# A change to a kernel

A Trainium2 kernel in raw Bass for eight cores. Each change is traced through the code before it is run; then its result is given, and at the end why.

## The inputs

From the reference program:

~~~python
kernel_name = 'mk_dlrm_tower_d1_rec_r8_bd1ec0'
~~~

The reference program's inputs, by name, type and shape, before any split over the cores:

~~~text
dense_ctx: float32 [512, 16]
ids: int32 [512, 39]
tbl_0: float32 [125000, 16]
tbl_1: float32 [1000, 16]
tbl_2: float32 [125000, 16]
tbl_3: float32 [12500, 16]
tbl_4: float32 [12500, 16]
tbl_5: float32 [1250, 16]
tbl_6: float32 [1000, 16]
tbl_7: float32 [1000, 16]
tbl_8: float32 [12500, 16]
tbl_9: float32 [1250, 16]
tbl_10: float32 [125000, 16]
tbl_11: float32 [1250, 16]
tbl_12: float32 [125000, 16]
tbl_13: float32 [1250, 16]
tbl_14: float32 [1250, 16]
tbl_15: float32 [1000, 16]
tbl_16: float32 [125000, 16]
tbl_17: float32 [12500, 16]
tbl_18: float32 [12500, 16]
tbl_19: float32 [125000, 16]
tbl_20: float32 [1000, 16]
tbl_21: float32 [125000, 16]
tbl_22: float32 [1250, 16]
tbl_23: float32 [1250, 16]
tbl_24: float32 [1250, 16]
tbl_25: float32 [125000, 16]
tbl_26: float32 [125000, 16]
tbl_27: float32 [12500, 16]
tbl_28: float32 [1000, 16]
tbl_29: float32 [1000, 16]
tbl_30: float32 [1250, 16]
tbl_31: float32 [125000, 16]
tbl_32: float32 [1250, 16]
tbl_33: float32 [1000, 16]
tbl_34: float32 [1250, 16]
tbl_35: float32 [12500, 16]
tbl_36: float32 [1000, 16]
tbl_37: float32 [12500, 16]
tbl_38: float32 [12500, 16]
W_top1: float32 [272, 512]
b_top1: float32 [512]
W_top2: float32 [512, 256]
b_top2: float32 [256]
W_top3: float32 [256, 1]
L0_rec_w0: float32 [39, 39, 128]
L0_rec_w1: float32 [39, 64, 128]
L0_rec_w2: float32 [39, 64, 128]
L0_rec_b0: float32 [128]
L0_rec_b1: float32 [128]
L0_rec_b2: float32 [128]
~~~

## The kernel

This version passes the check below. Lines that stand in the diff are not repeated here, as marked.

~~~python
from collections import namedtuple
from contextlib import ExitStack
import numpy as np
import concourse.bass as bass
from concourse import mybir
F32 = mybir.dt.float32
F32R = mybir.dt.float32r
I32 = mybir.dt.int32
ALU = mybir.AluOpType
ACT = mybir.ActivationFunctionType
AX_X = mybir.AxisListType.X
CORES = 8
BATCH = 512
ROWS = BATCH // CORES
FIELDS = 39
DIM = 16
MAPS = 128
HALF = MAPS // 2
DENSE = 16
HID1, HID2 = 512, 256
P = 128
CHUNK_ROWS = 16
CHUNKS = ROWS // CHUNK_ROWS
COLS = CHUNK_ROWS * DIM
# ... lines 25 to 38 stand in the diff
UNITS = L12_TILES // UNIT
# ... lines 40 to 50 stand in the diff
Unit = namedtuple("Unit", "layer chunk g tiles low")
# ... lines 52 to 62 stand in the diff
SPLITS = [i for i, u in enumerate(ORDER) if u.low != "W"]
PAIRS = [i for i, u in enumerate(ORDER) if u.layer > 0 and u.g == LAST]
# ... lines 65 to 100 stand in the diff
            return ctx.enter_context(nc.sbuf_tensor(name, shape, dt))
        def bank(name):
# ... lines 103 to 113 stand in the diff
        w_whole = {k: sb(f"w{k}_whole", [P, len(WHOLE_TILES), MAPS]) for k in (1, 2)}
        w_hi = {k: sb(f"w{k}_hi", [P, len(SPLIT_TILES), MAPS], F32R) for k in (1, 2)}
        w_lo = {k: sb(f"w{k}_lo", [P, len(SPLIT_TILES), MAPS], F32R) for k in (1, 2)}
# ... lines 117 to 122 stand in the diff
        lows = sb("lows", [P, PART_SLOTS, UNIT, COLS], F32R)
        pair_parts = sb("pair_parts", [P, PAIR_SLOTS, COLS], F32R)
        direct2 = sb("direct2", [P, 2, COLS])
        feats = sb("feats", [P, 2, ROWS])
        y_sb = sb("y_sb", [1, ROWS])
        direct01 = x_rep
        def room(chunk, tile, rows, inner, count):
            tiles = -(-inner * count // COLS)
# ... lines 131 to 160 stand in the diff
        tower_in = sem("tower_in")
        rows_known = sem("rows_known")
        gathers_done = [sem(f"gathers_done{c}") for c in range(CHUNKS)]
        last_gathers_done = [sem(f"last_gathers_done{c}") for c in range(CHUNKS)]
        w0_added = sem("w0_added")
        w_hi_ready = {k: sem(f"w{k}_hi_ready") for k in range(3)}
        w_lo_ready = {k: sem(f"w{k}_lo_ready") for k in range(3)}
        x_stored = [sem(f"x_stored{c}") for c in range(CHUNKS)]
# ... lines 169 to 177 stand in the diff
        units_used = sem("units_used")
        xk_ready = [sem(f"xk_ready{c}") for c in range(CHUNKS)]
        z_out = [sem(f"z_out{b}") for b in range(Z_BANKS)]
        direct01_out = [sem(f"direct01_out{c}") for c in range(CHUNKS)]
        direct2_out = sem("direct2_out")
        direct01_summed = sem("direct01_summed")
        direct2_summed = sem("direct2_summed")
        tower_mm = sem("tower_mm")
        hid_ready = {"act": sem("hid_ready_act"), "dve": sem("hid_ready_dve")}
        y_ready = sem("y_ready")
        stored = sem("stored")
        block = ctx.enter_context(nc.Block())
        def first_of(loads, g):
            return max(g0 for g0, _ in loads if g0 <= g)
        def rows_of(i):
            return R0 if ORDER[i].layer == 0 else P
        def his_until(i):
            return SPLITS.index(i) + 1
        def lows_until(i):
            return sum(ORDER[j].low == ORDER[i].low for j in SPLITS if j <= i)
        def product_of(i):
            return products[0:rows_of(i), i % PRODUCT_SLOTS, 0:len(ORDER[i].tiles), :]
        def part_of(parts, i):
            return parts[0:rows_of(i), FULL_SPLITS.index(i) % PART_SLOTS, 0:len(ORDER[i].tiles), :]
        def paired(i):
# ... lines 203 to 208 stand in the diff
                u, lo = products[HALF:P, i % PRODUCT_SLOTS, UNIT - 1, :], hi
            else:
                u, hi, lo = product_of(i), part_of(highs, i), part_of(lows, i)
            return engine.tensor_tensor(lo, u, hi.bitcast(F32), ALU.subtract)
# ... lines 213 to 234 stand in the diff
                sp.dma_start(x_spread[:, c, PAIRED_TILE, :],
                             x_rows[c, FIELDS - 1, :].partition_broadcast(P)).then_inc(x_last_in[c], 16)
            def fill(c):
                sp.wait_ge(x_seeded[c], 2 * 16)
                for q0, q1 in FILLS[c]:
                    t0, t1 = q0 * UNIT, min(q1 * UNIT, PAIRED_TILE)
                    for a in range(1, SEED):
                        sp.dma_start(x_spread[a:P:SEED, c, t0:t1, :], x_spread[0:P:SEED, c, t0:t1, :]
# ... lines 243 to 278 stand in the diff
            sp.dma_start(wt1_sb, w_top1[0:2 * P, :].rearrange("(a p) m -> p a m", p=P)).then_inc(tower_in, 16)
            sp.dma_start(wt1d_sb, w_top1[2 * P:2 * P + DENSE, :]).then_inc(tower_in, 16)
            sp.dma_start(wt2_sb, w_top2.rearrange("(a p) m -> p a m", p=P)).then_inc(tower_in, 16)
            sp.dma_start(dense_sb[:, :], dense_t).then_inc(tower_in, 16)
            sp.wait_ge(y_ready, 1)
            sp.dma_start(out, y_sb[:, :]).then_inc(stored, 16)
            sp.wait_ge(stored, 16)
        @block.gpsimd
        def _(pool):
            pool.wait_ge(rows_known, 1)
            for c in range(CHUNKS):
                for i in range(SLOTS):
                    n, done = (P, gathers_done[c]) if i < SLOTS - 1 else (LAST_ROWS, last_gathers_done[c])
                    nc.gpsimd.indirect_dma_start(
                        out=gathered[0:n, c, i, :], out_offset=None, in_=tables,
                        in_offset=bass.IndirectOffsetOnAxis(
                            ap=rows_sb[0:n, c * SLOTS + i:c * SLOTS + i + 1], axis=0),
                    ).then_inc(done, 16)
            for i in SPLITS:
                if ORDER[i].low == "P":
                    pool.wait_ge(his_made, his_until(i))
                    if paired(i):
                        for c in range(CHUNKS):
                            pool.wait_ge(gathers_done[c], 16 * (SLOTS - 1))
                            pool.wait_ge(last_gathers_done[c], 16)
                    if lows_until(i) > 1:
                        pool.wait_ge(low_made["P"], lows_until(i) - 1)
                    low_part(nc.gpsimd, i).then_inc(low_made["P"], 1)
        @block.scalar
        def _(act):
            def store_x(c):
                def store(row, i0, i1, n):
                    rows = x_dram[c, row * CHUNK_ROWS:row * CHUNK_ROWS + (i1 - i0) * n, :]
                    act.dma_start(rows.rearrange("(i p) d -> p i d", p=n), gathered[0:n, c, i0:i1, :]
# ... lines 313 to 339 stand in the diff
                        act.wait_ge(direct2_summed, c - 1)
# ... lines 341 to 368 stand in the diff
                    act.wait_ge(w0_added, 1)
                    nc.scalar.activation(w0_hi[:, :, :], w0_sb[:, :, :], ACT.Copy).then_inc(w_hi_ready[0], 1)
                if u.low != "W":
                    high_part(i)
                for layer, c in outs.get(i, ()):
                    stage_out(layer, c)
            for k in range(0, len(HIDDEN), 2):
                hidden, hid_bank, bias = HIDDEN[k]
                act.wait_ge(tower_mm, k + 1)
                nc.scalar.activation(hidden, hid_bank, ACT.Relu, bias=bias).then_inc(hid_ready["act"], 1)
            act.wait_ge(tower_mm, HID1 // P + HID2 // P + 1)
# ... lines 380 to 385 stand in the diff
                                        ALU.subtract).then_inc(w_lo_ready[k], 1)
            def multiply(i):
                layer, c, g, tiles, _ = ORDER[i]
# ... lines 389 to 411 stand in the diff
                dve.wait_ge(his_made, his_until(i))
                low_part(nc.vector, i).then_inc(low_made["V"], 1)
            def sum01(c):
                for layer in range(2):
                    dve.wait_ge(z_out[Z_BANK[layer, c]], reads_before((layer, c)) + 3)
                nc.vector.tensor_reduce(feats[:, 0, c * CHUNK_ROWS:(c + 1) * CHUNK_ROWS],
                                        direct01[:, c, :].rearrange("p (b d) -> p b d", d=DIM), AX_X, ALU.add
                                        ).then_inc(direct01_summed, 1)
            def sum2(c):
                dve.wait_ge(z_out[Z_BANK[2, c]], reads_before((2, c)) + 1)
# ... lines 422 to 439 stand in the diff
                    split_low(2, w_raw[2], w_lo[2], w_hi[2])
                if i == W0_SPLIT_BEFORE:
                    split_low(0, w0_sb[:, :, :], w0_lo, w0_hi)
                multiply(i)
                while waiting and waiting[0] <= i - LOW_AFTER:
                    lower(waiting.pop(0))
                if u.low == "V":
                    waiting.append(i)
                for summed, c in sums.get(i, ()):
                    summed(c)
            for i in waiting:
                lower(i)
            sum2(CHUNKS - 1)
            for k in range(1, len(HIDDEN), 2):
                hidden, hid_bank, bias = HIDDEN[k]
                dve.wait_ge(tower_mm, k + 1)
# ... lines 456 to 466 stand in the diff
                    pe.wait_ge(products_made, i + 1)
                    for k, t in enumerate(tiles):
# ... lines 469 to 475 stand in the diff
                        s = t if layer == 0 else SPLIT_TILES.index(t)
                        hi, lo = (w0_hi, w0_lo) if layer == 0 else (w_hi[layer], w_lo[layer])
# ... lines 478 to 500 stand in the diff
                    pe.wait_ge(w_whole_in[u.layer], 16)
                if u.layer > 0 and u.chunk == 0 and u.g == 1:
                    pe.wait_ge(w_lo_ready[u.layer], 1)
                if i == TOWER_BEFORE:
                    pe.wait_ge(tower_in, 4 * 16)
# ... lines 506 to 517 stand in the diff
            for a in range(HID1 // P):
                pe.wait_ge(hid_ready["act" if a % 2 == 0 else "dve"], a // 2 + 1)
                for m in range(HID2 // P):
                    mm = nc.tensor.matmul(hid2_banks[m], wt2_sb[:, a, m * P:(m + 1) * P], hid1[:, a, :],
                                          start=(a == 0), stop=(a == HID1 // P - 1))
                    if a == HID1 // P - 1:
                        mm.then_inc(tower_mm, 1)
            for m in range(HID2 // P):
                k = HID1 // P + m
                pe.wait_ge(hid_ready["act" if k % 2 == 0 else "dve"], k // 2 + 1)
                mm = nc.tensor.matmul(y_bank[0:1, :], small_sb[:, W_TOP3 + m:W_TOP3 + m + 1], hid2[:, m, :],
                                      start=(m == 0), stop=(m == HID2 // P - 1))
            mm.then_inc(tower_mm, 1)
def kernel(**inputs):
    import concourse.bacc as bacc
    from concourse.bass_utils import run_bass_kernel_spmd
    def arr(name):
        return np.ascontiguousarray(inputs[name])
    tables = [arr(f"tbl_{f}") for f in range(FIELDS)]
    starts = np.cumsum([0] + [t.shape[0] for t in tables[:-1]]).astype(np.int32)
    ids = arr("ids").astype(np.int32)
    padded = np.zeros((CORES, CHUNKS, CHUNK_ROWS, SLOTS * SLOT_FIELDS), np.int32)
    padded[..., :FIELDS] = ids.reshape(CORES, CHUNKS, CHUNK_ROWS, FIELDS)
    ids_laid = padded.reshape(CORES, CHUNKS, CHUNK_ROWS, SLOTS, SLOT_FIELDS).transpose(0, 4, 2, 1, 3).reshape(
        CORES, P, CHUNKS * SLOTS)
    bases = np.zeros(SLOTS * SLOT_FIELDS, np.int32)
    bases[:FIELDS] = starts
# ... lines 545 to 571 stand in the diff
        "w_top2": arr("W_top2"),
    }
    dense = arr("dense_ctx").reshape(CORES, ROWS, DENSE)
    feeds = [dict(shared,
# ... lines 576 to 582 stand in the diff
    interaction_tower(nc, *args)
    r = run_bass_kernel_spmd(nc, [{f"in_{k}": feed[k] for k in names} for feed in feeds],
                             core_ids=list(range(CORES)))
    return np.concatenate([r.results[core]["out_y"].reshape(ROWS, 1) for core in range(CORES)], axis=0)
~~~

## The check

Each version is built for the chip and then run in the instruction-level simulator with its race detector on. The run must end, and the outputs must be finite and agree with the reference within bounds. A version can fail by a data race, a semaphore race, a deadlock, NaN or inf, wrong values, a read of memory that it has not written, or a refusal by the build. The simulator fills memory that was never written with NaN and refuses most reads of bytes that still belong to an earlier tile. The race detector takes semaphore waits and drains, with what follows from them, as order. Queue order serves between TensorE's matmuls and transposes, except in the row-tile case below; on another engine it does not order a compute instruction's write after an earlier compute instruction's read, whatever the distance. It also counts as data races, when nothing orders them, two engines on one PSUM bank and 32-partition quadrant, reads included; two matmuls from different row tiles of one tiling mode into one bank and quadrant; and two Pool instructions in which different Q7 cores both read or both write the same 16 partitions, the cores being counted from each operand's start partition. A wait on an engine's compute instruction covers its earlier compute instructions. Most reads of SBUF or PSUM bytes last written under another tensor's name are refused, padding included.

## Change 1, to the kernel above

~~~diff
--- before.py
+++ after.py
@@ -25,14 +25,13 @@
 SLOT_FIELDS = P // CHUNK_ROWS
 SLOTS = -(-FIELDS // SLOT_FIELDS)
 LAST_ROWS = (FIELDS - SLOT_FIELDS * (SLOTS - 1)) * CHUNK_ROWS
-AGAIN_SLOTS = 3
-CIRCLE = FIELDS + AGAIN_SLOTS * SLOT_FIELDS
 REP = 3
-STEP = P // REP
-R0 = REP * STEP
+R0 = REP * FIELDS
 SHIFTS = (FIELDS + 1) // 2
 L0_TILES = -(-SHIFTS // REP)
-assert REP * L0_TILES - 1 + STEP <= CIRCLE
+CIRCLE = R0 + REP * (L0_TILES - 1)
+LOW_ROW = P // 2
+HL = LOW_ROW + FIELDS
 L12_TILES = -(-FIELDS // 2)
 PAIRED_TILE = L12_TILES - 1
 UNIT = 4
@@ -40,11 +39,8 @@
 L0_UNIT = 2
 L0_UNITS = -(-L0_TILES // L0_UNIT)
 LAST = UNITS - 1
-LOWS = {
-    (0, 0): "WWWW", (0, 1): "WWWW", (0, 2): "PPPP", (0, 3): "PPPP",
-    (1, 0): "WVVVV", (1, 1): "WVVPV", (1, 2): "WPPPP", (1, 3): "WPPPP",
-    (2, 0): "WPPPP", (2, 1): "WPPPP", (2, 2): "WPPPP", (2, 3): "WPPPV",
-}
+LOWS = {(0, 0): "WWWW", (0, 1): "WWWW", (0, 2): "WPWW", (0, 3): "PWWV", (1, 0): "WPVVP", (1, 1): "WPPPP",
+        (1, 2): "WVPPP", (1, 3): "WPVPP", (2, 0): "WVVPP", (2, 1): "WPPPP", (2, 2): "WVPPP", (2, 3): "WPVVV"}
 SPLIT_TILES = list(range(UNIT, UNIT * LAST)) + [PAIRED_TILE]
 WHOLE_TILES = list(range(UNIT)) + list(range(UNIT * LAST, PAIRED_TILE))
 STORED_TILES = SPLIT_TILES + WHOLE_TILES
@@ -52,11 +48,10 @@
 def unit(layer, chunk, g):
     size, n = (L0_UNIT, L0_TILES) if layer == 0 else (UNIT, L12_TILES)
     return Unit(layer, chunk, g, list(range(size * g, min(size * (g + 1), n))), LOWS[layer, chunk][g])
-SEQUENCE = ("00:0 00:1 00:2 00:3 10:0 10:1 10:2 10:3 01:0 01:1 10:4 01:2 01:3 "
-            "11:0 02:0 20:0 02:1 11:1 02:2 20:1 02:3 11:2 20:2 11:3 20:3 11:4 20:4 "
-            "12:0 03:0 21:0 03:1 12:1 03:2 21:1 03:3 12:2 21:2 12:3 21:3 12:4 21:4 "
-            "13:0 13:1 22:0 13:2 13:3 22:1 13:4 22:2 22:3 22:4 "
-            "23:0 23:1 23:2 23:3 23:4")
+SEQUENCE = ("00:0 00:1 00:2 00:3 10:0 10:1 01:0 10:2 10:3 01:1 01:2 01:3 10:4 02:0 02:1 11:0 "
+            "11:1 11:2 20:0 02:2 02:3 20:1 11:3 11:4 20:2 20:3 20:4 03:0 21:0 21:1 03:1 21:2 "
+            "12:0 12:1 12:2 03:2 03:3 12:3 12:4 21:3 13:0 13:1 22:0 13:2 13:3 13:4 22:1 22:2 "
+            "21:4 22:3 22:4 23:0 23:1 23:2 23:3 23:4")
 ORDER = [unit(int(s[0]), int(s[1]), int(s[3])) for s in SEQUENCE.split()]
 PLACE = {(u.layer, u.chunk, u.g): i for i, u in enumerate(ORDER)}
 assert len(PLACE) == len(ORDER) == CHUNKS * (L0_UNITS + 2 * UNITS)
@@ -65,36 +60,50 @@
 FULL_SPLITS = [i for i in SPLITS if i not in PAIRS]
 STAGE_END = {(layer, c): max(PLACE[u.layer, u.chunk, u.g] for u in ORDER if (u.layer, u.chunk) == (layer, c))
              for layer in range(3) for c in range(CHUNKS)}
+SECOND_AFTER, USED = [], {}
+waiting = []
+for i, u in enumerate(ORDER):
+    late = list(waiting)
+    waiting = [i] if u.low != "W" else []
+    if waiting and STAGE_END[u.layer, u.chunk] == i:
+        late, waiting = late + waiting, []
+    SECOND_AFTER.append(late)
+    for j in ([i] if u.low == "W" else []) + late:
+        USED[j] = len(USED) + 1
+assert not waiting
 L0_ORDER = [i for i, u in enumerate(ORDER) if u.layer == 0]
-Z_BANK = {(0, 0): 0, (1, 0): 1, (0, 1): 2, (1, 1): 3, (0, 2): 0, (2, 0): 1, (1, 2): 0, (0, 3): 2, (2, 1): 1,
-          (1, 3): 2, (2, 2): 3, (2, 3): 1}
-Z_BANKS = 4
+Z_BANK = {(0, 0): 0, (1, 0): 1, (0, 1): 2, (0, 2): 0, (1, 1): 2, (2, 0): 1, (0, 3): 0, (2, 1): 2, (1, 2): 1,
+          (1, 3): 0, (2, 2): 1, (2, 3): 0}
+Z_BANKS = 3
+XK_BANKS = 3
 STAGES = sorted(Z_BANK, key=lambda s: PLACE[s[0], s[1], 0])
 def reads_of(layer):
     return 1 if layer == 2 else 3
 def reads_before(stage):
     return sum(reads_of(s[0]) for s in STAGES[:STAGES.index(stage)] if Z_BANK[s] == Z_BANK[stage])
-L0_LOADS = [[(0, 1), (1, L0_UNITS)]] + 3 * [[(0, L0_UNITS)]]
-FILLS = [[(1, 3), (3, UNITS)]] + 3 * [[(0, 2), (2, UNITS)]]
+DIRECT = 2
+FILLS = [[(2, 3), (3, UNITS)]] + 3 * [[(0, 2), (2, UNITS)]]
 SEED = 4
 PRODUCT_SLOTS = 6
 PART_SLOTS = 5
 PAIR_SLOTS = 2
 LOW_AFTER = 1
-STORE_BEFORE = {1: PLACE[0, 0, 3], 2: PLACE[0, 0, 3], 3: PLACE[1, 0, 3]}
-COPY_BEFORE = {1: PLACE[0, 1, 0], 2: PLACE[0, 2, 0], 3: PLACE[0, 3, 0]}
-OUT_LAG = {(0, 0): 0, (1, 0): 1, (0, 1): 0, (1, 1): 2, (0, 2): 1, (2, 0): 2, (1, 2): 2, (0, 3): 1, (2, 1): 2,
-           (1, 3): 2, (2, 2): 2, (2, 3): 0}
+STORE_BEFORE = {1: PLACE[0, 0, 0], 2: PLACE[1, 0, 0], 3: PLACE[0, 1, 2]}
+COPY_BEFORE = {1: PLACE[1, 0, 0], 2: PLACE[0, 1, 2], 3: PLACE[0, 2, 3]}
+SHIFT_BEFORE = {(1, 0): PLACE[1, 0, 0], (1, 1): PLACE[1, 0, 1], (1, 2): PLACE[1, 0, 3], (1, 3): PLACE[0, 1, 3], (2, 0): PLACE[1, 0, 4], (2, 1): PLACE[1, 0, 4], (2, 2): PLACE[1, 1, 0], (2, 3): PLACE[1, 1, 1], (3, 0): PLACE[2, 0, 2], (3, 1): PLACE[2, 1, 0], (3, 2): PLACE[2, 1, 1], (3, 3): PLACE[1, 2, 0]}
+OUT_LAG = {(0, 0): 0, (0, 1): 2, (0, 2): 2, (0, 3): 2, (1, 0): 2, (1, 1): 2, (1, 2): 2, (1, 3): 2, (2, 0): 3,
+           (2, 1): 1, (2, 2): 3, (2, 3): 0}
 W1_HIGH_BEFORE = PLACE[0, 0, 3]
-W1_SPLIT_BEFORE = PLACE[1, 0, 0]
-W2_SPLIT_BEFORE = PLACE[0, 1, 0]
-W0_SPLIT_BEFORE = PLACE[1, 1, 0]
-TOWER_BEFORE = PLACE[2, 3, 3]
+W1_SPLIT_BEFORE = PLACE[0, 0, 1]
+W2_SPLIT_BEFORE = PLACE[0, 1, 3]
+W0_SPLIT_BEFORE = PLACE[0, 1, 3]
+TOWER_BEFORE = PLACE[2, 2, 4]
 B_LAYERS, B_TOP1 = 0, 3
 B_TOP2 = B_TOP1 + HID1 // P
 W_TOP3 = B_TOP2 + HID2 // P
 SMALL = W_TOP3 + HID2 // P
-def interaction_tower(nc, tables, ids_bases, small, w0_parts, w1, w2, dense_t, w_top1, w_top2, out):
+CONSTS = CIRCLE + SMALL
+def interaction_tower(nc, tables, ids_bases, consts, w0_parts, w1, w2, dense_t, w_top1, w_top2, out):
     ctx = ExitStack()
     with ctx:
         def sb(name, shape, dt=F32):
@@ -103,11 +112,12 @@
             return ctx.enter_context(nc.psum_tensor(name, [P, 2, COLS], F32))
         def sem(name):
             return ctx.enter_context(nc.semaphore(name))
-        x_dram = nc.dram_tensor("x_dram", (CHUNKS, CIRCLE * CHUNK_ROWS, DIM), F32, kind="Internal").ap()
+        x_dram = nc.dram_tensor("x_dram", (CHUNKS, FIELDS * CHUNK_ROWS, DIM), F32, kind="Internal").ap()
         x_rows = x_dram.rearrange("c (f b) d -> c f (b d)", b=CHUNK_ROWS)
         ids_sb = sb("ids_sb", [P, 2, CHUNKS * SLOTS], I32)
         rows_sb = sb("rows_sb", [P, CHUNKS * SLOTS], I32)
-        small_sb = sb("small_sb", [P, SMALL])
+        consts_sb = sb("consts_sb", [P, CONSTS])
+        circle_r = sb("circle_r", [HL, CIRCLE], F32R)
         w0_sb = sb("w0_sb", [R0, L0_TILES, MAPS])
         w0_hi = sb("w0_hi", [R0, L0_TILES, MAPS], F32R)
         w0_lo = sb("w0_lo", [R0, L0_TILES, MAPS], F32R)
@@ -117,6 +127,8 @@
         dense_sb = sb("dense_sb", [DENSE, ROWS])
         gathered = sb("gathered", [P, CHUNKS, SLOTS, DIM])
         x_rep = sb("x_rep", [P, CHUNKS, COLS])
+        x_twice = sb("x_twice", [HL, CHUNKS, COLS])
+        x_hl = sb("x_hl", [HL, CHUNKS, COLS], F32R)
         x_spread = sb("x_spread", [P, CHUNKS, L12_TILES, COLS])
         products = sb("products", [P, PRODUCT_SLOTS, UNIT, COLS])
         highs = sb("highs", [P, PART_SLOTS, UNIT, COLS], F32R)
@@ -131,30 +143,29 @@
             return x_spread[0:rows, chunk, tile:tile + tiles, :].rearrange("p a n -> p (a n)")[
                 :, 0:inner * count].rearrange("p (j s) -> p j s", s=inner)
         w_raw = {1: room(2, 0, P, MAPS, len(SPLIT_TILES)), 2: room(2, 7, P, MAPS, len(SPLIT_TILES))}
-        w0_raw = room(3, 0, R0, MAPS, 2 * L0_TILES)
-        SHIFT_HOME = {0: 7, 1: 0, 2: 7}
-        shifted = [x_spread[:, 3, SHIFT_HOME[c]:SHIFT_HOME[c] + L0_TILES, :] for c in range(3)]
-        shifted.append(sb("shifted3", [P, L0_TILES, COLS])[:, :, :])
+        w0_raw = room(3, 0, P, MAPS, 2 * L0_TILES)
         wt1_sb = room(0, 0, P, HID1, 2)
         wt1d_sb = room(0, 4, DENSE, HID1, 1)[:, 0, :]
         wt2_sb = room(0, 6, P, HID2, HID1 // P)
-        xk = [bank(f"xk{c}") for c in range(CHUNKS)]
+        circle_raw = consts_sb[0:HL, 0:CIRCLE]
+        small_sb = consts_sb[:, CIRCLE:CONSTS]
+        xk_banks = [bank(f"xk{i}") for i in range(XK_BANKS)]
         z_banks = [bank(f"z{i}") for i in range(Z_BANKS)]
-        xk_of = [b[:, 0, :] for b in xk]
-        x_of = [b[:, 1, :] for b in xk]
+        shift_banks = [bank(f"shifted{i}") for i in range(2)]
+        xk = [xk_banks[c % XK_BANKS][:, 0, :] for c in range(CHUNKS)]
         z = {s: z_banks[b][:, 0, :] for s, b in Z_BANK.items()}
         tower_z = sorted((b for b in range(Z_BANKS) if b != Z_BANK[2, CHUNKS - 1]),
                          key=lambda b: max(STAGE_END[s] for s in STAGES if Z_BANK[s] == b))
-        hid1_banks = [b[:, 0, 0:ROWS] for b in xk[0:3]] + [z_banks[tower_z[0]][:, 0, 0:ROWS]]
-        hid2_banks = [z_banks[b][:, 0, 0:ROWS] for b in tower_z[1:]]
-        y_bank = xk[0][:, 1, 0:ROWS]
+        hid1_banks = [b[:, 0, 0:ROWS] for b in (shift_banks[0], shift_banks[1], xk_banks[1], z_banks[tower_z[0]])]
+        hid2_banks = [xk_banks[2][:, 0, 0:ROWS], z_banks[tower_z[1]][:, 0, 0:ROWS]]
+        y_bank = shift_banks[0][:, 1, 0:ROWS]
         hid1 = products[:, 0, 0:2, :].rearrange("p a n -> p (a n)")[:, 0:HID1 // P * ROWS].rearrange(
             "p (m b) -> p m b", b=ROWS)
         hid2 = products[:, 0, 2, 0:HID2 // P * ROWS].rearrange("p (m b) -> p m b", b=ROWS)
         HIDDEN = ([(hid1[:, m, :], hid1_banks[m], small_sb[:, B_TOP1 + m:B_TOP1 + m + 1]) for m in range(HID1 // P)]
                   + [(hid2[:, m, :], hid2_banks[m], small_sb[:, B_TOP2 + m:B_TOP2 + m + 1]) for m in range(HID2 // P)])
         ids_in = sem("ids_in")
-        small_in = sem("small_in")
+        consts_in = sem("consts_in")
         w0_in = sem("w0_in")
         w_split_in = {k: sem(f"w{k}_split_in") for k in (1, 2)}
         w_whole_in = {k: sem(f"w{k}_whole_in") for k in (1, 2)}
@@ -169,9 +180,13 @@
         x_spread_in = [[sem(f"x_spread_in{c}_{q}") for q in range(UNITS)] for c in range(CHUNKS)]
         x_seeded = [sem(f"x_seeded{c}") for c in range(CHUNKS)]
         x_last_in = [sem(f"x_last_in{c}") for c in range(CHUNKS)]
-        x_rep_ready = [sem(f"x_rep_ready{c}") for c in range(CHUNKS)]
+        circle_ready = sem("circle_ready")
+        x_cleared = sem("x_cleared")
+        x_twice_in = [sem(f"x_twice_in{c}") for c in range(CHUNKS)]
+        x_hi_made = sem("x_hi_made")
+        x_lo_made = sem("x_lo_made")
+        shift_made = sem("shift_made")
         x_rep_in = [sem(f"x_rep_in{c}") for c in range(CHUNKS)]
-        shifted_in = [[sem(f"shifted_in{c}_{g}") for g in range(L0_UNITS)] for c in range(CHUNKS)]
         products_made = sem("products_made")
         his_made = sem("his_made")
         low_made = {"V": sem("vector_lows"), "P": sem("pool_lows")}
@@ -203,6 +218,8 @@
             return i in PAIRS
         def pair_part(i):
             return pair_parts[:, PAIRS.index(i) % PAIR_SLOTS, :]
+        def shift_bank(c, g):
+            return shift_banks[(L0_UNITS * c + g) % 2]
         def low_part(engine, i):
             if paired(i):
                 hi = pair_part(i)[HALF:P, :]
@@ -213,22 +230,18 @@
         @block.sync
         def _(sp):
             sp.dma_start(ids_sb[:, :, :], ids_bases).then_inc(ids_in, 16)
+            sp.dma_start(consts_sb[:, :], consts).then_inc(consts_in, 16)
             sp.dma_start(w0_raw, w0_parts).then_inc(w0_in, 16)
-            sp.dma_start(small_sb[:, :], small).then_inc(small_in, 16)
             n = len(SPLIT_TILES)
             sp.dma_start(w_whole[1][:, :, :], w1[:, n:, :]).then_inc(w_whole_in[1], 16)
-            def load_rep(c):
-                rows = bass.AP(x_dram.tensor, c * CIRCLE * COLS, [[COLS, STEP], [0, REP], [1, COLS]])
+            def load_x(c):
+                for row in (0, LOW_ROW):
+                    sp.dma_start(x_twice[row:row + FIELDS, c, :], x_rows[c, :, :]).then_inc(x_twice_in[c], 16)
+                rows = bass.AP(x_dram.tensor, c * FIELDS * COLS, [[COLS, FIELDS], [0, REP], [1, COLS]])
                 sp.dma_start(x_rep[0:R0, c, :], rows).then_inc(x_rep_in[c], 16)
-            def load_shifted(c, g0, g1):
-                t0, t1 = g0 * L0_UNIT, min(g1 * L0_UNIT, L0_TILES)
-                rows = bass.AP(x_dram.tensor, (c * CIRCLE + t0) * COLS,
-                               [[COLS, STEP], [L0_TILES * COLS, REP], [1, (t1 - t0) * COLS]])
-                sp.dma_start(shifted[c][0:R0, t0:t1, :].rearrange("p t n -> p (t n)"), rows
-                             ).then_inc(shifted_in[c][g0], 16)
             def seed(c, t0):
                 for i in range(2):
-                    rows = bass.AP(x_dram.tensor, (c * CIRCLE + i * PAIRED_TILE + t0) * COLS,
+                    rows = bass.AP(x_dram.tensor, (c * FIELDS + i * PAIRED_TILE + t0) * COLS,
                                    [[0, HALF // SEED], [1, (PAIRED_TILE - t0) * COLS]])
                     sp.dma_start(x_spread[i * HALF:(i + 1) * HALF:SEED, c, t0:PAIRED_TILE, :].rearrange(
                         "p t n -> p (t n)"), rows).then_inc(x_seeded[c], 16)
@@ -243,36 +256,33 @@
                                      ).then_inc(x_spread_in[c][q0], 16)
             sp.wait_ge(gathers_done[0], 16 * (SLOTS - 1))
             sp.dma_start(w_raw[1], w1[:, 0:n, :]).then_inc(w_split_in[1], 16)
-            sp.wait_ge(x_stored[0], 3 * 16)
-            load_rep(0)
-            for g0, g1 in L0_LOADS[0]:
-                load_shifted(0, g0, g1)
-            for i in range(2):
-                rows = bass.AP(x_dram.tensor, i * PAIRED_TILE * COLS, [[0, HALF], [1, UNIT * COLS]])
-                sp.dma_start(x_spread[i * HALF:(i + 1) * HALF, 0, 0:UNIT, :].rearrange("p t n -> p (t n)"), rows
-                             ).then_inc(x_spread_in[0][0], 16)
-            seed(0, UNIT)
+            sp.wait_ge(x_cleared, 1)
+            sp.wait_ge(x_stored[0], 2 * 16)
+            load_x(0)
+            for g in range(DIRECT):
+                t0 = g * UNIT
+                for i in range(2):
+                    rows = bass.AP(x_dram.tensor, (i * PAIRED_TILE + t0) * COLS, [[0, HALF], [1, UNIT * COLS]])
+                    sp.dma_start(x_spread[i * HALF:(i + 1) * HALF, 0, t0:t0 + UNIT, :].rearrange("p t n -> p (t n)"),
+                                 rows).then_inc(x_spread_in[0][g], 16)
+                if g == 0:
+                    seed(0, DIRECT * UNIT)
             sp.dma_start(w_whole[2][:, :, :], w2[:, n:, :]).then_inc(w_whole_in[2], 16)
             fill(0)
-            sp.wait_ge(w0_added, 1)
-            sp.wait_ge(x_stored[1], 3 * 16)
-            load_rep(1)
-            load_shifted(1, 0, L0_UNITS)
+            sp.wait_ge(x_stored[1], 2 * 16)
+            load_x(1)
             sp.dma_start(w_raw[2], w2[:, 0:n, :]).then_inc(w_split_in[2], 16)
             seed(1, 0)
-            sp.wait_ge(products_made, STAGE_END[0, 0] + 1)
-            sp.wait_ge(x_stored[2], 3 * 16)
-            load_rep(2)
+            sp.wait_ge(x_stored[2], 2 * 16)
+            load_x(2)
             fill(1)
-            load_shifted(2, 0, L0_UNITS)
             sp.wait_ge(w_lo_ready[1], 1)
             sp.wait_ge(w_lo_ready[2], 1)
             seed(2, 0)
-            sp.wait_ge(x_stored[3], 3 * 16)
-            load_rep(3)
-            load_shifted(3, 0, L0_UNITS)
+            sp.wait_ge(x_stored[3], 2 * 16)
+            load_x(3)
             fill(2)
-            sp.wait_ge(products_made, max(STAGE_END[0, 1], STAGE_END[0, 2]) + 1)
+            sp.wait_ge(w0_added, 1)
             seed(3, 0)
             fill(3)
             sp.wait_ge(products_made, STAGE_END[2, 0] + 1)
@@ -313,27 +323,26 @@
                                   ).then_inc(x_stored[c], 16)
                 act.wait_ge(gathers_done[c], 16 * (SLOTS - 1))
                 store(0, 0, SLOTS - 1, P)
-                store(FIELDS, 0, AGAIN_SLOTS, P)
                 act.wait_ge(last_gathers_done[c], 16)
                 store(SLOT_FIELDS * (SLOTS - 1), SLOTS - 1, SLOTS, LAST_ROWS)
-            def copy_x(c):
-                act.wait_ge(x_rep_in[c], 16)
-                nc.scalar.activation(x_of[c][0:R0, :], x_rep[0:R0, c, :], ACT.Copy).then_inc(x_rep_ready[c], 1)
+            def split_x_high(c):
+                act.wait_ge(x_twice_in[c], 2 * 16)
+                nc.scalar.activation(x_hl[:, c, :], x_twice[:, c, :], ACT.Copy).then_inc(x_hi_made, 1)
             def high_part(i):
                 act.wait_ge(products_made, i + 1)
                 if paired(i):
                     n = PAIRS.index(i)
                     if n >= PAIR_SLOTS:
-                        act.wait_ge(units_used, PAIRS[n - PAIR_SLOTS] + 1)
+                        act.wait_ge(units_used, USED[PAIRS[n - PAIR_SLOTS]])
                     src, dst = products[:, i % PRODUCT_SLOTS, UNIT - 1, :], pair_part(i)
                 else:
                     n = FULL_SPLITS.index(i)
                     if n >= PART_SLOTS:
-                        act.wait_ge(units_used, FULL_SPLITS[n - PART_SLOTS] + 1)
+                        act.wait_ge(units_used, USED[FULL_SPLITS[n - PART_SLOTS]])
                     src, dst = product_of(i), part_of(highs, i)
                 nc.scalar.activation(dst, src, ACT.Copy).then_inc(his_made, 1)
             def stage_out(layer, c):
-                act.wait_ge(units_used, STAGE_END[layer, c] + 1)
+                act.wait_ge(units_used, USED[STAGE_END[layer, c]])
                 zc, read = z[layer, c], z_out[Z_BANK[layer, c]]
                 if layer == 2:
                     if c >= 2:
@@ -341,28 +350,31 @@
                     nc.scalar.activation(direct2[:, c % 2, :], zc, ACT.Relu, bias=small_sb[:, 2:3]).then_inc(read, 1)
                     return
                 bias = small_sb[0:HALF, layer:layer + 1]
+                if layer == 0 and c >= XK_BANKS:
+                    act.wait_ge(products_made, STAGE_END[2, c - XK_BANKS] + 1)
                 for half in (slice(0, HALF), slice(HALF, P)):
-                    nc.scalar.activation(xk_of[c][half, :], zc[0:HALF, :], ACT.Relu, bias=bias).then_inc(read, 1)
+                    nc.scalar.activation(xk[c][half, :], zc[0:HALF, :], ACT.Relu, bias=bias).then_inc(read, 1)
                 nc.scalar.activation(direct01[layer * HALF:(layer + 1) * HALF, c, :], zc[HALF:P, :], ACT.Relu,
                                      bias=small_sb[HALF:P, layer:layer + 1]).then_inc(read, 1)
             def split_high(k, raw, whole_in):
                 act.wait_ge(whole_in, 16)
                 nc.scalar.activation(w_hi[k][:, :, :], raw, ACT.Copy).then_inc(w_hi_ready[k], 1)
-            act.wait_ge(small_in, 16)
+            act.wait_ge(consts_in, 16)
+            nc.scalar.activation(circle_r[:, :], circle_raw, ACT.Copy).then_inc(circle_ready, 1)
             store_x(0)
-            copy_x(0)
+            split_x_high(0)
             outs = {}
             for stage, lag in OUT_LAG.items():
                 outs.setdefault(STAGE_END[stage] + lag, []).append(stage)
             for i, u in enumerate(ORDER):
+                if i == W1_HIGH_BEFORE:
+                    split_high(1, w_raw[1], w_split_in[1])
                 for c, at in STORE_BEFORE.items():
                     if at == i:
                         store_x(c)
                 for c, at in COPY_BEFORE.items():
                     if at == i:
-                        copy_x(c)
-                if i == W1_HIGH_BEFORE:
-                    split_high(1, w_raw[1], w_split_in[1])
+                        split_x_high(c)
                 if i == W2_SPLIT_BEFORE:
                     split_high(2, w_raw[2], w_split_in[2])
                 if i == W0_SPLIT_BEFORE:
@@ -380,6 +392,11 @@
             nc.scalar.activation(y_sb[:, :], y_bank[0:1, :], ACT.Copy).then_inc(y_ready, 1)
         @block.vector
         def _(dve):
+            def split_x_low(c):
+                dve.wait_ge(x_hi_made, c + 1)
+                hi = x_hl[LOW_ROW:HL, c, :]
+                nc.vector.tensor_tensor(hi, x_twice[LOW_ROW:HL, c, :], hi.bitcast(F32),
+                                        ALU.subtract).then_inc(x_lo_made, 1)
             def split_low(k, raw, lo, hi):
                 dve.wait_ge(w_hi_ready[k], 1)
                 nc.vector.tensor_tensor(lo[:, :, :], raw, hi[:, :, :].bitcast(F32),
@@ -389,23 +406,23 @@
                 if i >= PRODUCT_SLOTS:
                     before = i - PRODUCT_SLOTS
                     if ORDER[before].low == "W" or paired(before):
-                        dve.wait_ge(units_used, before + 1)
+                        dve.wait_ge(units_used, USED[before])
                     else:
                         dve.wait_ge(low_made[ORDER[before].low], lows_until(before))
                 n = rows_of(i)
                 if layer == 0:
-                    dve.wait_ge(x_rep_ready[c], 1)
-                    dve.wait_ge(shifted_in[c][first_of(L0_LOADS[c], g)], 16)
-                    spread, x = shifted[c][0:n, tiles[0]:tiles[0] + len(tiles), :], x_of[c][0:n, :]
+                    dve.wait_ge(x_rep_in[c], 16)
+                    dve.wait_ge(shift_made, L0_UNITS * c + g + 1)
+                    spread, x = shift_bank(c, g)[0:n, 0:len(tiles), :], x_rep[0:n, c, :]
                 else:
-                    if (c, g) == (0, 0):
-                        dve.wait_ge(x_spread_in[0][0], 2 * 16)
+                    if c == 0 and g < DIRECT:
+                        dve.wait_ge(x_spread_in[0][g], 2 * 16)
                     else:
                         dve.wait_ge(x_spread_in[c][first_of(FILLS[c], g)], 16 * (SEED - 1))
                     if g == LAST:
                         dve.wait_ge(x_last_in[c], 16)
                     dve.wait_ge(z_out[Z_BANK[layer - 1, c]], reads_before((layer - 1, c)) + 2)
-                    spread, x = x_spread[:, c, tiles[0]:tiles[0] + len(tiles), :], xk_of[c]
+                    spread, x = x_spread[:, c, tiles[0]:tiles[0] + len(tiles), :], xk[c]
                 nc.vector.tensor_tensor(product_of(i), spread, x.unsqueeze(1).to_broadcast([n, len(tiles), COLS]),
                                         ALU.mult).then_inc(products_made, 1)
             def lower(i):
@@ -422,18 +439,23 @@
                 nc.vector.tensor_reduce(feats[:, 1, c * CHUNK_ROWS:(c + 1) * CHUNK_ROWS],
                                         direct2[:, c % 2, :].rearrange("p (b d) -> p b d", d=DIM), AX_X, ALU.add
                                         ).then_inc(direct2_summed, 1)
+            nc.vector.memset(x_twice[32:LOW_ROW, :, :], 0.0).then_inc(x_cleared, 1)
             dve.wait_ge(ids_in, 16)
             nc.vector.tensor_tensor(rows_sb[:, :], ids_sb[:, 0, :], ids_sb[:, 1, :], ALU.add).then_inc(rows_known, 1)
             dve.wait_ge(w0_in, 16)
             dve.wait_ge(last_gathers_done[0], 16)
-            nc.vector.tensor_tensor(w0_sb[:, :, :], w0_raw[:, 0:L0_TILES, :], w0_raw[:, L0_TILES:, :],
+            nc.vector.tensor_tensor(w0_sb[:, :, :], w0_raw[0:R0, 0:L0_TILES, :], w0_raw[0:R0, L0_TILES:, :],
                                     ALU.add).then_inc(w0_added, 1)
+            split_x_low(0)
             sums = {}
             for (layer, c), lag in OUT_LAG.items():
                 if layer > 0 and (layer, c) != (2, CHUNKS - 1):
                     sums.setdefault(STAGE_END[layer, c] + lag + 2, []).append((sum01 if layer == 1 else sum2, c))
             waiting = []
             for i, u in enumerate(ORDER):
+                for c, at in COPY_BEFORE.items():
+                    if at == i:
+                        split_x_low(c)
                 if i == W1_SPLIT_BEFORE:
                     split_low(1, w_raw[1], w_lo[1], w_hi[1])
                 if i == W2_SPLIT_BEFORE:
@@ -456,11 +478,20 @@
                 nc.vector.tensor_scalar(hidden, hid_bank, bias, 0.0, ALU.add, ALU.max).then_inc(hid_ready["dve"], 1)
         @block.tensor
         def _(pe):
-            def accumulate(i):
+            def shift_x(c, g):
+                pe.wait_ge(x_lo_made, c + 1)
+                use = L0_UNITS * c + g
+                if use >= 2:
+                    pe.wait_ge(products_made, PLACE[0, (use - 2) // L0_UNITS, (use - 2) % L0_UNITS] + 1)
+                for k, t in enumerate(ORDER[PLACE[0, c, g]].tiles):
+                    last = nc.tensor.matmul(shift_bank(c, g)[0:R0, k, :], circle_r[:, REP * t:REP * t + R0],
+                                            x_hl[:, c, :], start=True, stop=True)
+                last.then_inc(shift_made, 1)
+            def first_pass(i):
                 layer, c, g, tiles, low = ORDER[i]
                 zc = z[layer, c]
                 n = rows_of(i)
-                end = L0_TILES - 1 if layer == 0 else L12_TILES - 1
+                end = L0_TILES - 1
                 if g == 0 and reads_before((layer, c)):
                     pe.wait_ge(z_out[Z_BANK[layer, c]], reads_before((layer, c)))
                 if low == "W" or paired(i):
@@ -469,7 +500,10 @@
                         if layer > 0 and t == PAIRED_TILE:
                             continue
                         w = w0_sb[0:n, t, :] if layer == 0 else w_whole[layer][:, WHOLE_TILES.index(t), :]
-                        last = nc.tensor.matmul(zc, w, product_of(i)[:, k, :], start=(t == 0), stop=(t == end))
+                        last = nc.tensor.matmul(zc, w, product_of(i)[:, k, :], start=(t == 0),
+                                                stop=(layer == 0 and t == end))
+                    if low == "W":
+                        last.then_inc(units_used, 1)
                 else:
                     pe.wait_ge(his_made, his_until(i))
                     for k, t in enumerate(tiles):
@@ -478,23 +512,36 @@
                         high = part_of(highs, i)[:, k, :]
                         nc.tensor.matmul(zc, hi[0:n, s, :], high, start=(t == 0), stop=False)
                         nc.tensor.matmul(zc, lo[0:n, s, :], high, start=False, stop=False)
+            def second_pass(i):
+                layer, c, g, tiles, low = ORDER[i]
+                zc = z[layer, c]
+                n = rows_of(i)
+                if paired(i):
+                    s = SPLIT_TILES.index(PAIRED_TILE)
+                    pe.wait_ge(low_made[low], lows_until(i))
+                    nc.tensor.matmul(zc, w_lo[layer][0:HALF, s, :], pair_part(i)[0:HALF, :], start=False, stop=False)
+                    last = nc.tensor.matmul(zc, w_hi[layer][:, s, :], pair_part(i), start=False, stop=True)
+                else:
                     pe.wait_ge(low_made[low], lows_until(i))
                     for k, t in enumerate(tiles):
                         s = t if layer == 0 else SPLIT_TILES.index(t)
                         hi = w0_hi if layer == 0 else w_hi[layer]
                         last = nc.tensor.matmul(zc, hi[0:n, s, :], part_of(lows, i)[:, k, :], start=False,
-                                                stop=(t == end))
-                if paired(i):
-                    s = SPLIT_TILES.index(PAIRED_TILE)
-                    pe.wait_ge(low_made[low], lows_until(i))
-                    nc.tensor.matmul(zc, w_lo[layer][0:HALF, s, :], pair_part(i)[0:HALF, :], start=False, stop=False)
-                    last = nc.tensor.matmul(zc, w_hi[layer][:, s, :], pair_part(i), start=False, stop=True)
+                                                stop=(layer == 0 and t == L0_TILES - 1))
                 last.then_inc(units_used, 1)
             def tower1(m, half, **ends):
                 return nc.tensor.matmul(hid1_banks[m], wt1_sb[:, half, m * P:(m + 1) * P], feats[:, half, :], **ends)
+            pe.wait_ge(circle_ready, 1)
+            shift_x(0, 0)
+            shift_x(0, 1)
             for i, u in enumerate(ORDER):
+                for (c, g), at in SHIFT_BEFORE.items():
+                    if at == i:
+                        shift_x(c, g)
                 if i == 0:
                     pe.wait_ge(w0_added, 1)
+                if u.layer == 0 and u.chunk == 0 and u.g + 2 < L0_UNITS:
+                    shift_x(0, u.g + 2)
                 if u.low != "W" and u.layer == 0:
                     pe.wait_ge(w_lo_ready[0], 1)
                 if u.layer > 0 and u.chunk == 0 and u.g == 0:
@@ -506,12 +553,14 @@
                     pe.wait_ge(direct01_summed, CHUNKS)
                     pe.wait_ge(products_made, STAGE_END[2, 2] + 1)
                     pe.wait_ge(z_out[tower_z[0]], sum(reads_of(s[0]) for s in STAGES if Z_BANK[s] == tower_z[0]))
-                    pe.wait_ge(small_in, 16)
+                    pe.wait_ge(products_made, STAGE_END[0, 3] + 1)
                     for m in range(HID1 // P):
                         nc.tensor.matmul(hid1_banks[m], wt1d_sb[:, m * P:(m + 1) * P], dense_sb[:, :],
                                          start=True, stop=False)
                         tower1(m, 0, start=False, stop=False)
-                accumulate(i)
+                first_pass(i)
+                for j in SECOND_AFTER[i]:
+                    second_pass(j)
             pe.wait_ge(direct2_summed, CHUNKS)
             for m in range(HID1 // P):
                 tower1(m, 1, start=False, stop=True).then_inc(tower_mm, 1)
@@ -545,27 +594,31 @@
     bases = np.tile(np.repeat(bases.reshape(SLOTS, SLOT_FIELDS).T, CHUNK_ROWS, axis=0), CHUNKS)
     f = np.arange(FIELDS)
     w0 = arr("L0_rec_w0")
-    upper = np.zeros((STEP, REP, L0_TILES, MAPS), np.float32)
-    lower = np.zeros_like(upper)
+    w0_parts = np.zeros((P, 2, L0_TILES, MAPS), np.float32)
     for s in range(SHIFTS):
         j, t = divmod(s, L0_TILES)
-        upper[f, j, t] = w0[f, (f + s) % FIELDS]
+        w0_parts[REP * f + j, 0, t] = w0[f, (f + s) % FIELDS]
         if s:
-            lower[f, j, t] = w0[(f + s) % FIELDS, f]
-    w0_parts = np.concatenate([upper.reshape(R0, L0_TILES, MAPS), lower.reshape(R0, L0_TILES, MAPS)], axis=1)
+            w0_parts[REP * f + j, 1, t] = w0[(f + s) % FIELDS, f]
+    w0_parts = w0_parts.reshape(P, 2 * L0_TILES, MAPS)
+    consts = np.zeros((P, CONSTS), np.float32)
+    for q in range(CIRCLE):
+        field = (q // REP + L0_TILES * (q % REP)) % FIELDS
+        consts[field, q] = 1
+        consts[LOW_ROW + field, q] = 1
     def split_first(w):
         fields = [(t, t + PAIRED_TILE) for t in range(PAIRED_TILE)] + [(FIELDS - 1, FIELDS - 1)]
         halves = w.reshape(FIELDS, HALF, MAPS)[np.array(fields)]
         return np.ascontiguousarray(halves.reshape(L12_TILES, P, MAPS)[STORED_TILES].transpose(1, 0, 2))
     def column(name, parts):
         return np.ascontiguousarray(arr(name).reshape(parts, P).T)
-    small = np.concatenate([
+    consts[:, CIRCLE:] = np.concatenate([
         column("L0_rec_b0", 1), column("L0_rec_b1", 1), column("L0_rec_b2", 1),
         column("b_top1", HID1 // P), column("b_top2", HID2 // P), column("W_top3", HID2 // P)], axis=1)
     shared = {
         "tables": np.concatenate(tables, axis=0),
-        "small": np.ascontiguousarray(small),
-        "w0_parts": np.ascontiguousarray(w0_parts),
+        "consts": consts,
+        "w0_parts": w0_parts,
         "w1": split_first(arr("L0_rec_w1")),
         "w2": split_first(arr("L0_rec_w2")),
         "w_top1": arr("W_top1"),
@@ -576,7 +629,7 @@
                   ids_bases=np.ascontiguousarray(np.stack([ids_laid[core], bases], axis=1)),
                   dense_t=np.ascontiguousarray(dense[core].T)) for core in range(CORES)]
     nc = bacc.Bacc("TRN2", target_bir_lowering=False, num_devices=1)
-    names = ("tables", "ids_bases", "small", "w0_parts", "w1", "w2", "dense_t", "w_top1", "w_top2")
+    names = ("tables", "ids_bases", "consts", "w0_parts", "w1", "w2", "dense_t", "w_top1", "w_top2")
     args = [nc.dram_tensor(f"in_{k}", feeds[0][k].shape, mybir.dt.from_np(feeds[0][k].dtype),
                            kind="ExternalInput").ap() for k in names]
     args.append(nc.dram_tensor("out_y", (1, ROWS), F32, kind="ExternalOutput").ap())
~~~

### Trace

1. Hunks in order. Constants: `R0 = 117`, `L0_TILES = 7`, `CIRCLE = 135`, `HL = 103`, new `LOWS` and `SEQUENCE`. `SECOND_AFTER`/`USED` replace `i + 1` as targets on `units_used`. Banks: `Z_BANKS = 3`, `XK_BANKS = 3`, two shift banks. SBUF gains `consts_sb`, `circle_r`, `x_twice`, `x_hl` and loses `shifted3`. `x_dram` shrinks to 39 fields. SP loads `x_twice` and `x_rep`, with no shifted copies. ACT splits `x_twice`, DVE makes the low half, PE runs `shift_x` and a split `first_pass`/`second_pass`. Host data becomes `consts` and `w0_parts`.

2. Does the permutation give the right fields? For q = 3t + r and r = 3f + j, the host sets field (f + t + 7j) mod 39. The weights sit at row 3f+j for shift s = 7j + t. `x_rep` repeats each field three times, so row 3f+j is x_f. All three agree. The last slice is 18:135, inside 135. Slot j=2, t=6 has zero weight but a finite operand.

3. Are rows 39..63 of the contraction written? `memset(x_twice[32:LOW_ROW, :, :], 0.0)` covers rows 32..63 for all chunks. SP waits for `x_cleared` before its DMAs overwrite rows 32..38. ACT waits for `x_twice_in[c]` at 32 and writes all 103 rows of `x_hl`. DVE waits for `x_hi_made` and replaces rows 64..102; both its inputs start at 64. PE waits for `x_lo_made`. `circle_raw` comes from an array of zeros, so its middle rows are zero. No NaN can enter.

4. PSUM: 3 + 3 + 2 = 8 banks. Each shift unit writes at most two 256-column halves of one bank. The second `start=True` clears bits only, as the Trainium skill's PSUM page says, and neither half accumulates further.

5. SBUF bytes per partition. Small tensors: ids 160, rows 80, consts 584, circle 540, dense 256, gathered 1280, feats 512, y 256 = 3668. Weights: 10752 + 7168 + 26624 = 44544. `x_rep`, `x_twice`, `x_hl`: 12288. `x_spread` 81920; `products` 24576; `highs` and `lows` 40960; `pair_parts` and `direct2` 4096. The sum is 212052, plus about 50 of padding, against about 208 KiB. It fits with under 1 KiB to spare.

6. Places: 00:0-3 are 0-3; 01:g are 6, 9, 10, 11; 02:g are 13, 14, 19, 20; 03:g are 27, 30, 35, 36. Stage ends: (1,0) 12, (1,1) 23, (2,0) 26, (1,2) 38, (1,3) 45, (2,1) 48, (2,2) 50, (2,3) 55. Fifty-six units, as asserted.

7. Can `shift_x` block? Uses 0 and 1 precede the loop; (0,2) at place 0 needs products 1, and (0,3) at place 1 needs 2. (1,0) at 4 needs 3; (1,1) at 5 needs 4; (1,2) at 8 needs 7; (1,3) at 11 needs 10. (2,0) and (2,1) at 12 need 11 and 12; (2,2) at 15 needs 14; (2,3) at 16 needs 15. (3,0) at 24 needs 20; (3,1) at 28 needs 21; (3,2) at 29 needs 28; (3,3) at 32 needs 31. Every target lies at or below the place number, so it depends only on earlier products. The calls run in count order, so `shift_made >= 4c+g+1` names the right bank. The tightest consumer is product 11 with its shift at 11: PE first finishes 10, a "W" unit, which needs nothing of multiply 11.

8. Does a stage-end second pass need a Vector low that comes too late? Unit 36 is "V", lowered after multiply 37. Multiply 37 waits for unit 31's Pool low and the `xk` of chunk 2, neither behind PE 36. Unit 55 is lowered after the loop. No cycle.

9. DVE's `split_low(1)` moved to place 1, while ACT's high part comes at 3. Does ACT reach 3? Before it, ACT only does `store_x(1)` at 0; units 0-2 have no high part and no stage leaves. `split_high(1, ...)` needs only its DMA, issued after the first gathers. ACT proceeds.

10. Copies at 4, 10 and 20. For chunk 3, SP needs `w_lo_ready[2]` (DVE place 11) and `x_stored[3]` (ACT place 10), both before 20. For chunk 2, the store is at 4 and SP holds `load_x(2)` behind nothing later. Chunk 1 is stored at 0. These close.

11. `USED` against PE increments: "W" units increment in `first_pass`, then the late list runs; the construction lists `[i]` if "W", then `late`. At 23 the order is 22, 23 in both. At 12 unit 11 is "W", so only 12 is late. Targets agree, and slot reuse goes through `USED` or `low_made`.

12. Z banks. Bank 0 holds 0-3, 13-20, 27-36, 40-45, 51-55; bank 1 holds 4-12, 18-26, 32-38, 42-50; bank 2 holds 6-11, 15-23, 28-48. Intervals are disjoint. Read-outs fall at 3, 22, 38, 47, 55; 14, 29, 40, 53; 13, 25, 49. Each precedes the next group, which PE gates on `z_out`.

13. `xk` bank 0 serves chunks 0 and 3. ACT's `stage_out(0, 3)` at 38 waits for `products_made` of `STAGE_END[2, 0] + 1` = 27, covering DVE's last read of chunk 0. `direct01` overwrites `x_rep[c]` only after `units_used` covers all layer-0 products, which now read `x_rep` directly.

14. The tower starts at place 50. `tower_z` is [2, 1]. PE waits for products 51, `z_out[2]` at 7 (ACT place 49), and `direct01_summed` 4 (DVE place 49). Shift banks were last read at product 36 and `xk` 1 at product 48. Bank 1 for hid2 is read out at 53, before ACT's first `hid_ready`. Removing the `small_in` wait leaves PE covered through `circle_ready`, after ACT's `consts_in`.

15. DMA ranges: `seed` reaches field 19 + 18 = 37, inside 39. Stores reach row 512 + 112 = 624, the whole extent. Chunk 0 units 0 and 1 wait for 2*16 on their own semaphores; units 2-4 map to fills 2, 3, 3. Raw weights in chunks 2 and 3 are overwritten only after `w_lo_ready` and `w0_added`.

16. Legality: layer-0 products take one PSUM input and one SBUF input. The float32r stationary slice has 117 columns at odd starts; elements are 4-byte aligned, and the Trainium skill states no evenness rule for it. That leaves a small doubt.

17. No fault was found. The riskiest new access is the reuse of `xk` bank 0 by chunk 3, closed by `act.wait_ge(products_made, STAGE_END[2, c - XK_BANKS] + 1)`. Remaining doubt lies with the tight SBUF total and the 117-column slice, both build matters. The forecast is a pass.

Verdict before the run: it passes the check (chance of passing: 87 in 100).

### Result

The version passed the check. It also gave the right result on a Trainium2 chip.

## Why change 1 passed

A near version failed with a data race:

~~~text
PsumBankConflict: PSUM bank conflict (core 0): Activation WRITE(xk0) and the earlier DVE READ(xk0) both use PSUM bank 0, partitions 0-31, and nothing orders them: the earlier instruction is DVE instruction #43 and engine Activation is only synchronized with DVE instructions through #37.
Prior Instruction I-666 : DVE TensorTensor wait:S[z_out1]>=2 out=[dt.float32@products_set+2048:[[6144, 128], [1, 1024]]] in=[dt.float32@x_spread_set+4096:[[20480, 128], [1, 1024]], dt.float32@xk0_set:[[512, 128], [0, 4], [1, 256]]] op=AluOpType.mult  update:S[products_made]++1
[cut]
~~~

From that version to this one (the hunks that bear on the fault; one other is left out):

~~~diff
--- before.py
+++ after.py
@@ -52,9 +49,8 @@
     size, n = (L0_UNIT, L0_TILES) if layer == 0 else (UNIT, L12_TILES)
     return Unit(layer, chunk, g, list(range(size * g, min(size * (g + 1), n))), LOWS[layer, chunk][g])
-SEQUENCE = ("00:0 00:1 00:2 00:3 10:0 10:1 10:2 10:3 01:0 01:1 10:4 01:2 01:3 "
-            "11:0 02:0 20:0 02:1 11:1 02:2 20:1 02:3 11:2 20:2 11:3 20:3 11:4 20:4 "
-            "12:0 03:0 21:0 03:1 12:1 03:2 21:1 03:3 12:2 21:2 12:3 21:3 12:4 21:4 "
-            "13:0 13:1 22:0 13:2 13:3 22:1 13:4 22:2 22:3 22:4 "
-            "23:0 23:1 23:2 23:3 23:4")
+SEQUENCE = ("00:0 00:1 00:2 00:3 10:0 10:1 01:0 10:2 10:3 01:1 01:2 01:3 10:4 02:0 02:1 11:0 "
+            "11:1 11:2 20:0 02:2 02:3 20:1 11:3 11:4 20:2 20:3 20:4 03:0 21:0 21:1 03:1 21:2 "
+            "12:0 12:1 12:2 03:2 03:3 12:3 12:4 21:3 13:0 13:1 22:0 13:2 13:3 13:4 22:1 22:2 "
+            "21:4 22:3 22:4 23:0 23:1 23:2 23:3 23:4")
 ORDER = [unit(int(s[0]), int(s[1]), int(s[3])) for s in SEQUENCE.split()]
 PLACE = {(u.layer, u.chunk, u.g): i for i, u in enumerate(ORDER)}
@@ -77,7 +73,8 @@
 assert not waiting
 L0_ORDER = [i for i, u in enumerate(ORDER) if u.layer == 0]
-Z_BANK = {(0, 0): 0, (1, 0): 1, (0, 1): 2, (1, 1): 3, (0, 2): 0, (2, 0): 1, (1, 2): 0, (0, 3): 2, (2, 1): 1,
-          (1, 3): 2, (2, 2): 3, (2, 3): 1}
-Z_BANKS = 4
+Z_BANK = {(0, 0): 0, (1, 0): 1, (0, 1): 2, (0, 2): 0, (1, 1): 2, (2, 0): 1, (0, 3): 0, (2, 1): 2, (1, 2): 1,
+          (1, 3): 0, (2, 2): 1, (2, 3): 0}
+Z_BANKS = 3
+XK_BANKS = 3
 STAGES = sorted(Z_BANK, key=lambda s: PLACE[s[0], s[1], 0])
 def reads_of(layer):
@@ -92,14 +89,14 @@
 PAIR_SLOTS = 2
 LOW_AFTER = 1
-STORE_BEFORE = {1: PLACE[0, 0, 0], 2: PLACE[1, 0, 1], 3: PLACE[1, 0, 3]}
-COPY_BEFORE = {1: PLACE[0, 1, 0], 2: PLACE[0, 2, 0], 3: PLACE[0, 3, 0]}
-SHIFT_BEFORE = {(c, g): PLACE[0, c, max(g - 1, 0)] for c in range(1, CHUNKS) for g in range(L0_UNITS)}
-OUT_LAG = {(0, 0): 0, (1, 0): 1, (0, 1): 0, (1, 1): 2, (0, 2): 1, (2, 0): 2, (1, 2): 2, (0, 3): 1, (2, 1): 2,
-           (1, 3): 2, (2, 2): 2, (2, 3): 0}
+STORE_BEFORE = {1: PLACE[0, 0, 0], 2: PLACE[1, 0, 0], 3: PLACE[0, 1, 2]}
+COPY_BEFORE = {1: PLACE[1, 0, 0], 2: PLACE[0, 1, 2], 3: PLACE[0, 2, 3]}
+SHIFT_BEFORE = {(1, 0): PLACE[1, 0, 0], (1, 1): PLACE[1, 0, 1], (1, 2): PLACE[1, 0, 3], (1, 3): PLACE[0, 1, 3], (2, 0): PLACE[1, 0, 4], (2, 1): PLACE[1, 0, 4], (2, 2): PLACE[1, 1, 0], (2, 3): PLACE[1, 1, 1], (3, 0): PLACE[2, 0, 2], (3, 1): PLACE[2, 1, 0], (3, 2): PLACE[2, 1, 1], (3, 3): PLACE[1, 2, 0]}
+OUT_LAG = {(0, 0): 0, (0, 1): 2, (0, 2): 2, (0, 3): 2, (1, 0): 2, (1, 1): 2, (1, 2): 2, (1, 3): 2, (2, 0): 3,
+           (2, 1): 1, (2, 2): 3, (2, 3): 0}
 W1_HIGH_BEFORE = PLACE[0, 0, 3]
-W1_SPLIT_BEFORE = PLACE[1, 0, 0]
-W2_SPLIT_BEFORE = PLACE[0, 1, 0]
-W0_SPLIT_BEFORE = PLACE[1, 1, 0]
-TOWER_BEFORE = PLACE[2, 3, 3]
+W1_SPLIT_BEFORE = PLACE[0, 0, 1]
+W2_SPLIT_BEFORE = PLACE[0, 1, 3]
+W0_SPLIT_BEFORE = PLACE[0, 1, 3]
+TOWER_BEFORE = PLACE[2, 2, 4]
 B_LAYERS, B_TOP1 = 0, 3
 B_TOP2 = B_TOP1 + HID1 // P
@@ -153,13 +150,13 @@
         circle_raw = consts_sb[0:HL, 0:CIRCLE]
         small_sb = consts_sb[:, CIRCLE:CONSTS]
-        xk_banks = [bank(f"xk{i}") for i in range(2)]
+        xk_banks = [bank(f"xk{i}") for i in range(XK_BANKS)]
         z_banks = [bank(f"z{i}") for i in range(Z_BANKS)]
         shift_banks = [bank(f"shifted{i}") for i in range(2)]
-        xk = [xk_banks[c % 2][:, c // 2, :] for c in range(CHUNKS)]
+        xk = [xk_banks[c % XK_BANKS][:, 0, :] for c in range(CHUNKS)]
         z = {s: z_banks[b][:, 0, :] for s, b in Z_BANK.items()}
         tower_z = sorted((b for b in range(Z_BANKS) if b != Z_BANK[2, CHUNKS - 1]),
                          key=lambda b: max(STAGE_END[s] for s in STAGES if Z_BANK[s] == b))
-        hid1_banks = [b[:, 0, 0:ROWS] for b in (shift_banks[0], shift_banks[1], xk_banks[0], z_banks[tower_z[0]])]
-        hid2_banks = [z_banks[b][:, 0, 0:ROWS] for b in tower_z[1:]]
+        hid1_banks = [b[:, 0, 0:ROWS] for b in (shift_banks[0], shift_banks[1], xk_banks[1], z_banks[tower_z[0]])]
+        hid2_banks = [xk_banks[2][:, 0, 0:ROWS], z_banks[tower_z[1]][:, 0, 0:ROWS]]
         y_bank = shift_banks[0][:, 1, 0:ROWS]
         hid1 = products[:, 0, 0:2, :].rearrange("p a n -> p (a n)")[:, 0:HID1 // P * ROWS].rearrange(
@@ -354,4 +351,6 @@
                     return
                 bias = small_sb[0:HALF, layer:layer + 1]
+                if layer == 0 and c >= XK_BANKS:
+                    act.wait_ge(products_made, STAGE_END[2, c - XK_BANKS] + 1)
                 for half in (slice(0, HALF), slice(HALF, P)):
                     nc.scalar.activation(xk[c][half, :], zc[0:HALF, :], ACT.Relu, bias=bias).then_inc(read, 1)
~~~

The easiest place to break is the PSUM bank holding `xk`. The deciding rule comes from the check and the PSUM page: two engines may not touch one bank and 32-partition quadrant unordered, even at different columns.

The near version had two `xk` banks, `xk_banks[c % 2][:, c // 2, :]`, so chunks 0 and 2 shared `xk0` in different halves. The message's read starts at `x_spread_set+4096`, tile 16 of chunk 0, and waits on `z_out1`: it is unit 20:4, place 26 of the old sequence. The ACT write is `stage_out(0, 2)`: stage end 20 plus lag 1, so place 21. The next writer of chunk 2's half, `stage_out(1, 2)`, waits for units that all come after place 26. The `units_used` wait of `stage_out(0, 2)` cannot reach product 26, which matches "only synchronized with DVE instructions through #37".

Here `xk_banks[c % XK_BANKS][:, 0, :]` with three banks gives chunk 2 its own bank. Only chunks 0 and 3 share. `stage_out(0, 3)` comes at place 38, and `act.wait_ge(products_made, STAGE_END[2, c - XK_BANKS] + 1)` asks for 27, covering product 26. At this schedule ACT is already past that: `high_part(37)` waited for 38 products. The bank split and the later place thus carry the order, and the wait states it. Dropping the wait alone was not run.

The trace in hindsight. The forecast was right. Step 13 decided it: it found chunks 0 and 3 in one bank and the target of 27. It did not note that `act.wait_ge(units_used, USED[STAGE_END[layer, c]])` and `high_part(37)` already order that read, so the new wait is not the sole protection step 17 suggests.

Step 7 is false in "Every target lies at or below the place number": `shift_x(0, 2)` at place 0 needs 1 product and `shift_x(0, 3)` at place 1 needs 2. Both need just the product of their own place, which waits for an earlier shift, so nothing blocks.

Step 16 says "at odd starts", but the slices start at 0, 3, 6, 9, 12, 15 and 18, so only three starts are odd.

The recounted SBUF sum is 212052 bytes. The result settles the fit and the 117-column float32r slice, both step 16 and 17 doubts, in the build and on the chip.

To carry over. When a change puts several chunks' buffers into fewer PSUM banks, find for each shared bank the last read of the old chunk and check that the next chunk's writer waits past it, even when the columns differ.
